# A change to a kernel

A Trainium2 kernel in raw Bass. Each change is traced through the code before it is run; then its result is given, and at the end why.

## The inputs

From the reference program:

~~~python
kernel_name = 'mk_adj_preln_d2_adj_r2_7977ea'
_drawn_inputs = setup_inputs
def setup_inputs(seed: int=0):
    np.random.seed(seed)
    _w = jnp.asarray
    def _rec_inputs():
        import jax
        import jax.numpy as jnp
        _gk = jax.random.key(seed)
        x = -0.0005207 + 1.001 * jax.random.normal(jax.random.fold_in(_gk, 1), (8192, 128), jnp.float32)
        _a = jax.random.bernoulli(jax.random.fold_in(_gk, 2), 0.000976562, (8192, 8192))
        adj = _a.astype(jnp.int32)
        return (x, adj)
    x, adj = _rec_inputs()
    def _L0_gnn_setup():
        import jax, jax.numpy as jnp
        import numpy as np
        N, D, H = (4096, 128, 128)
        KEEP_RATIO = 0.5
        TEMP = 1.0
        COS_EPS = 0.0001
        NEG = -9000000000000000.0
        def _cos_normalize(x):
            n = jnp.linalg.norm(x, axis=-1, keepdims=True)
            return x / jnp.maximum(n, COS_EPS)
        key = jax.random.key(seed)
        k1, k2, k3, k4 = jax.random.split(key, 4)
        features = jax.random.normal(k1, (N, D), dtype=jnp.float32)
        adj = jax.random.randint(k2, (N, N), 0, 2, dtype=jnp.int32)
        Wq = jax.random.normal(k3, (H, D), dtype=jnp.float32) * 0.001
        Wk = jax.random.normal(k4, (H, D), dtype=jnp.float32) * 0.001
        return {'features': features, 'adj': adj, 'Wq': Wq, 'Wk': Wk}
    _L0_gnn_all = _L0_gnn_setup()
    _L0_gnn_in = {k: v for k, v in _L0_gnn_all.items() if k in ('Wq', 'Wk')}
    del _L0_gnn_all
    def _L1_gnn_setup():
        import jax, jax.numpy as jnp
        import numpy as np
        N = 4096
        D_IN = 128
        D_OUT = 128
        NEG_INF = -9000000000000000.0
        key = jax.random.key(seed)
        k1, k2, k3, k4 = jax.random.split(key, 4)
        node_features = jax.random.normal(k1, (N, D_IN), dtype=jnp.float32)
        adjacency_matrix = jax.random.randint(k2, (N, N), 0, 2, dtype=jnp.int32)
        W = jax.random.normal(k3, (D_OUT, D_IN), dtype=jnp.float32) / np.sqrt(D_IN)
        b_W = jnp.zeros((D_OUT,), dtype=jnp.float32)
        a_vec = jax.random.normal(k4, (2 * D_OUT,), dtype=jnp.float32) / np.sqrt(2 * D_OUT)
        b_a = jnp.zeros((1,), dtype=jnp.float32)
        return {'node_features': node_features, 'adjacency_matrix': adjacency_matrix, 'W': W, 'b_W': b_W, 'a_vec': a_vec, 'b_a': b_a}
    _L1_gnn_all = _L1_gnn_setup()
    _L1_gnn_in = {k: v for k, v in _L1_gnn_all.items() if k in ('W', 'b_W', 'a_vec', 'b_a')}
    del _L1_gnn_all
    return {'x': x, 'adj': adj, 'L0_gnn_Wq': _L0_gnn_in['Wq'], 'L0_gnn_Wk': _L0_gnn_in['Wk'], 'L1_gnn_W': _L1_gnn_in['W'], 'L1_gnn_b_W': _L1_gnn_in['b_W'], 'L1_gnn_a_vec': _L1_gnn_in['a_vec'], 'L1_gnn_b_a': _L1_gnn_in['b_a']}
def setup_inputs(seed=0):
    import zlib
    import numpy as np
    out = dict(_drawn_inputs(seed))
    spreads = {'L1_gnn_b_W': (0.0, 0.1)}
    factors = {}
    for name, (base, spread) in spreads.items():
        noise = np.random.default_rng([zlib.crc32(name.encode()), seed]).standard_normal(out[name].shape)
        drawn = base * np.exp(spread * noise) if base else spread * noise
        out[name] = jnp.asarray(drawn.astype(out[name].dtype))
    for name, factor in factors.items():
        out[name] = (out[name] * factor).astype(out[name].dtype)
    return out
~~~

## The kernel

This version passes the check below. Parts that the changes do not touch are left out, as marked.

~~~python
import concourse.bass as bass
from concourse import mybir
from contextlib import ExitStack
class Chain:
    def __init__(self, eng, sem):
        self.eng, self.sem, self.at, self.n = eng, sem, 0, 0
    def __call__(self, instruction):
        self.n += 1
        instruction.then_inc(self.sem, 1)
        self.eng.wait_ge(self.sem, self.at + self.n)
    def add(self, instruction):
        self.n += 1
# ... lines 13 to 17 left out
        self.start, self.first, self.per = self.at + self.n, first, per
        self.at, self.n = self.start + (i - first) * per, 0
    def ended(self, end):
        assert self.n == self.per, (self.n, self.per)
        self.at, self.n = self.start + (end - self.first) * self.per, 0
def peel(eng, link, first, end, body):
    before = link.n if link else 0
    body(first, True)
    per = link.n - before if link else 0
    with eng.Fori(first + 1, end) as i:
# ... lines 28 to 30 left out
    if link:
        link.ended(end)
def adjacency_layers(nc, x, adj, wq, wk, w, b_w, a_vec, b_a, out):
    fp32, fp16, bf16, i32, fp8 = mybir.dt.float32, mybir.dt.float16, mybir.dt.bfloat16, mybir.dt.int32, mybir.dt.float8e4
    ALU, ACT, AX = mybir.AluOpType, mybir.ActivationFunctionType, mybir.AxisListType
    N, D = x.shape
    P = 128
# ... lines 38 to 49 left out
    S, K = 24, 5
    QT, C = 8, 27
    NQ = T // QT
    SPAN = ((0, 4), (2, 8), (5, 11), (8, 14), (12, 18), (15, 21), (18, 24), (21, 27))
    GIVEN = (range(0, 4), range(4, 8), range(8, 11), range(11, 14), range(14, 18), range(18, 21), range(21, 24), range(24, 27))
    SETS = ((range(0, 2), range(2, 4)), (range(4, 6), range(6, 8)), (range(8, 11),), (range(11, 14),),
            (range(14, 16), range(16, 18)), (range(18, 21),), (range(21, 24),), (range(24, 27),))
    MOST, WIDE = 4, 6 * P
    SLOTS = K + MOST
    PAIRED = [(end - first) for first, end in SPAN]
    AT1, MASKS1 = 8, 10
    GR1, CR1 = 7, 28
    RN, ONE = D, D + 1
    ROW = D + 2
    CODE, ID, OFF, REC = D, D + S, D + S + 1, D + S + 2
# ... lines 65 to 84 left out
    def block_rows_of(tab, t, n):
        b, s = divmod(t, TB)
        return tab[1 + b * TB * P:1 + (b + 1) * TB * P, :].rearrange("(p s) c -> p s c", s=TB)[:, s:s + n, :]
    ctx = ExitStack()
    with ctx:
        def sb(name, shape, dt=fp32):
            return ctx.enter_context(nc.sbuf_tensor(name, shape, dt))
        def sem(name):
            return ctx.enter_context(nc.semaphore(name))
        ident, below, iota = sb("ident", [P, P]), sb("below", [P, P]), sb("iota", [P, WIDE], fp16)
# ... lines 95 to 98 left out
        edge_at = sb("edge_at", [P, C])
# ... lines 100 to 109 left out
        idx_own, idx_shared = sb("idx_own", [P, T, K], i32), sb("idx_shared", [P, NQ, C], i32)
# ... lines 111 to 165 left out
        expo.append(keyi[:, :].rearrange("p (a s) -> p a s", a=2))
# ... lines 167 to 170 left out
        ps = [ctx.enter_context(nc.psum_tensor(f"ps{i}", [P, 512], fp32))[:, :] for i in range(8)]
        keys_ps = ps[0:2]
        pv_ps, E_ps, second_ps, off_ps = ps[2:4], ps[4:6], ps[6], ps[7]
        off0_ps = ps[2]
        def spread(a, n):
            return a.unsqueeze(2).to_broadcast([P, a.shape[1], n])
        def repeat(a, n):
            return a.unsqueeze(1).to_broadcast([P, n, a.shape[1]])
# ... lines 179 to 187 left out
        def loads_sync(sp):
# ... lines 189 to 192 left out
            for k, m in enumerate((wq, wk, w)):
# ... lines 194 to 206 left out
            for p, tab in enumerate((tab0, tab1)):
                sp.dma_start(tab[0:1, :], edge_row[:, p, :]).then_inc(s_edge, 16)
        def constants_gpsimd(pool):
            link = Chain(pool, s_cpool)
            link(nc.gpsimd.memset(ident[:, :], 0.0))
            nc.gpsimd.affine_select(out=ident[:, :], in_=ident[:, :], compare_op=ALU.not_equal,
# ... lines 213 to 224 left out
            nc.gpsimd.iota(edge_at[:, :], [[P, C]], base=K, channel_multiplier=1,
# ... lines 226 to 233 left out
        def weights_tensor(pe):
            pe.wait_ge(s_const, 2)
            pe.wait_ge(s_w, 128)
            nc.tensor.transpose(ps[3][:, 0:D], wraw[:, 0:D], ident[:, :])
            nc.tensor.transpose(ps[3][:, D:2 * D], wraw[:, D:2 * D], ident[:, :])
            nc.tensor.matmul(ps[3][:, 2 * D:3 * D], wraw[:, D:2 * D], wraw[:, 0:D], start=True, stop=True).then_inc(s_wt, 1)
            nc.tensor.transpose(ps[7][:, 0:D], wraw[:, 2 * D:3 * D], ident[:, :])
            nc.tensor.matmul(ps[7][:, D:D + 2], wraw[:, 2 * D:3 * D], avec[:, :], start=True, stop=True)
            nc.tensor.matmul(ps[7][:, 2 * D:3 * D], column[0:1, 0:1].to_broadcast([1, P]), brow[0:1, 0:D], start=True, stop=True)
            pe.wait_ge(s_asum, 1)
            nc.tensor.matmul(ps[7][:, 3 * D:3 * D + 1], bcol[:, 0:1].to_broadcast([P, P]), asum[:, :], start=True, stop=False)
            nc.tensor.matmul(ps[7][:, 3 * D:3 * D + 1], column[0:1, 0:1].to_broadcast([1, P]), brow[0:1, D:D + 1], start=False,
                             stop=True).then_inc(s_wt, 1)
        def constants_vector(dve, link):
# ... lines 248 to 255 left out
            for u in range(QT):
                nc.vector.memset(shift[:, u:u + 1], P * SPAN[u][0] + 0.5).then_inc(s_cdve, 1)
# ... lines 258 to 260 left out
            for b in range(BITS):
                nc.vector.tensor_scalar(fold[:, b, :], ident[:, :], float(1 << (POS + b + ONE8)), None,
                                        ALU.mult).then_inc(s_cdve, 1)
        MADE = 2 + HR + 2 + QT + BITS
        def weights_vector(dve):
# ... lines 266 to 268 left out
            nc.vector.tensor_scalar(proj[:, 0:2 * D], ps[3][:, 0:2 * D], 1.0 / KEEP, None, ALU.mult).then_inc(s_wcopied, 1)
            nc.vector.tensor_scalar(proj[:, 2 * D:3 * D], ps[3][:, 2 * D:3 * D], KEEP ** -2, None,
                                    ALU.mult).then_inc(s_wcopied, 1)
            dve.wait_ge(s_wt, 2)
            nc.vector.tensor_copy(wa[:, :], ps[7][:, 0:ROW]).then_inc(s_wcopied, 1)
            nc.vector.tensor_copy(bias[:, :], ps[7][:, 2 * D:3 * D]).then_inc(s_wcopied, 1)
            nc.vector.tensor_copy(c0[:, :], ps[7][:, 3 * D:3 * D + 1]).then_inc(s_wcopied, 1)
        COPIED = 5
        class Second:
# ... lines 278 to 292 left out
                act.wait_ge(self.var, i + 1)
                if i >= 1:
                    act.wait_ge(self.stats, i)
                nc.scalar.activation(lnv[:, :], mv2[i % 2][:, :, 1], ACT.Ln, bias=eps[:, :]).then_inc(self.root, 1)
                act.wait_ge(self.root, 2 * i + 1)
                nc.scalar.activation(root0[:, :], lnv[:, :], ACT.Exp, scale=-0.5).then_inc(self.root, 1)
            def vector_stats(self, dve, link, i):
                dve.wait_ge(self.root, 2 * i + 2)
                link(nc.vector.tensor_tensor(newton[:, :], root0[:, :], root0[:, :], ALU.mult))
                link(nc.vector.scalar_tensor_tensor(out=newton[:, :], in0=mv2[i % 2][:, :, 1], scalar=EPS, in1=newton[:, :],
                                                    op0=ALU.add, op1=ALU.mult))
                link(nc.vector.tensor_scalar(newton[:, :], newton[:, :], -0.5, 1.5, ALU.mult, ALU.add))
                two = slice(2 * i, 2 * i + 2)
                link(nc.vector.tensor_tensor(rstd_all[:, two], newton[:, :], root0[:, :], ALU.mult))
                nc.vector.scalar_tensor_tensor(out=nb_all[:, two], in0=mv2[i % 2][:, :, 0], scalar=-1.0, in1=rstd_all[:, two],
                                               op0=ALU.mult, op1=ALU.mult).then_inc(self.stats, 1)
            def scalar_h(self, act, i):
                act.wait_ge(self.stats, i + 1)
                if i >= 1:
                    act.wait_ge(self.tr, i)
                for p in range(2):
                    t = 2 * i + p
                    last = nc.scalar.activation(h2[:, p, :], res[:, t, :], ACT.Relu, bias=nb_all[:, t:t + 1],
                                                scale=rstd_all[:, t:t + 1])
                    last.then_inc(self.h, 1)
            def tensor_tr(self, pe, i):
                pe.wait_ge(self.h, 2 * i + 2)
                if i >= 1:
                    pe.wait_ge(self.rows, 2 * i)
                for p in range(2):
                    last = nc.tensor.transpose(second_ps[:, p * D:(p + 1) * D], h2[:, p, :], ident[:, :])
                last.then_inc(self.tr, 1)
            def scalar_hT(self, act, i):
                act.wait_ge(self.tr, i + 1)
                if i >= 1:
                    act.wait_ge(self.pr, i)
                nc.scalar.activation(hT2[:, :], second_ps[:, 0:2 * D], ACT.Copy,
                                     accum_out=hsum[:, i:i + 1]).then_inc(self.hT, 1)
            def tensor_pr(self, pe, i):
                pe.wait_ge(self.hT, i + 1)
                for p in range(2):
                    last = nc.tensor.matmul(second_ps[:, p * 256:p * 256 + ROW], hT2[:, p * D:(p + 1) * D], wa[:, :],
                                            start=True, stop=True)
                last.then_inc(self.pr, 1)
            def scalar_rows(self, act, i):
                act.wait_ge(self.pr, i + 1)
                if i >= 1:
                    act.wait_ge(self.stored, 16 * i)
                got_ps = second_ps.rearrange("p (s c) -> p s c", s=2)
                nc.scalar.activation(tw[:, :, 0:D + 1], got_ps[:, :, 0:D + 1], ACT.Copy).then_inc(self.rows, 1)
                nc.scalar.activation(s1_all[:, 2 * i:2 * i + 2], got_ps[:, :, D + 1], ACT.Identity,
                                     bias=c0[:, :]).then_inc(self.rows, 1)
                act.wait_ge(self.rows, 2 * i + 2)
                act.dma_start(self.rows_at(tab1, 2 * i, 2), tw[:, :, :]).then_inc(self.stored, 16)
            def all_stored(self, eng):
                eng.wait_ge(self.stored, 16 * PAIRS)
        s_var, s_dev, s_n2, s_nrm = sem("t0_variances"), sem("t0_deviations"), sem("t0_norms2"), sem("t0_norms")
        s_ln, s_h, s_tr, s_hT = sem("t0_stats"), sem("t0_h"), sem("t0_transposed"), sem("t0_hT")
        s_qk, s_k, s_sq, s_rows, s_kp = sem("t0_qk"), sem("t0_k"), sem("t0_squares"), sem("t0_rows"), sem("t0_keys")
        s_tst, s_kc, s_res0 = [sem(f"t0_stored_{p}") for p in range(HR)], sem("t0_keys_copied"), sem("t0_residuals")
        s_free, s_n, s_off = sem("keys_free"), sem("spill_counts"), sem("spill_offsets")
        s_took = sem("spill_offsets_taken")
        s_R, s_E, s_Eev, s_idx = sem("owner_mask"), sem("owner_rows"), sem("owner_rows_copied"), sem("shared_idx_written")
        s_own, s_last = sem("own_idx_written"), sem("last_own_gathered")
        s_g = [[sem(f"{tag}_gathered_{q}") for q in range(GR)] for tag in ("own", "spill")]
        s_prod, s_red, s_ex = sem("l0_products"), sem("l0_scores"), sem("l0_weights")
        s_dg, s_W, s_pv, s_fin = sem("l0_diag"), sem("l0_spill_weights"), sem("l0_weighted"), sem("l0_finished")
        s_ch0, s_flagT, s_flag, s_miss = sem("l0_chain"), sem("flag_transposed"), sem("flag_set"), sem("flag_columns")
        second = Second("second", block_rows_of)
        pos[0] = 0
        R1 = [take(WIDE) for _ in range(4)]
        mask = [take(WIDE // 2).bitcast(bf16) for _ in range(MASKS1)]
        sc = [take(K + WIDE) for _ in range(2)]
        WT = [take(WIDE).rearrange("p (s c) -> p s c", c=P) for _ in range(2)]
        outb = [take(D) for _ in range(4)]
        assert pos[0] <= RING * PIECE
        pos[0] = g_at
        GO = [take(K * ROW).rearrange("p (s c) -> p s c", s=K) for _ in range(GR1)]
        GS = take(CR1 * ROW).rearrange("p (s c) -> p s c", s=CR1)
        rest = [h2[:, p, :] for p in range(2)]
# ... lines 373 to 379 stand in the diff
        s_R1 = sem("l1_owner_mask")
        s_go = [*s_g[0], *s_g[1][0:GR1 - GR]]
        go_before = [16 * K * len(range(q, T, GR)) for q in range(GR)]
        go_before[(T - 1) % GR] -= 16 * (K - 3)
        go_before += [16 * sum(len(GIVEN[t % QT]) for t in range(q, T, GR)) for q in range(GR)]
        s_gs = [sem(f"l1_spill_gathered_{u}") for u in range(QT)]
        s_T, s_sc, s_ex1, s_tr1 = sem("l1_edge_scores"), sem("l1_scores"), sem("l1_exp"), sem("l1_weights_transposed")
        s_WT, s_dg1, s_pv1, s_rows1 = sem("l1_spill_weights"), sem("l1_diag"), sem("l1_weighted"), sem("l1_rows")
        s_out = [sem(f"l1_stored_{q}") for q in range(4)]
        def span(t):
            first, end = SPAN[t % QT]
            return first, end - first
        def runs(t):
            g, n = C * (t // QT) + GIVEN[t % QT][0], len(GIVEN[t % QT])
            a = min(n, CR - g % CR)
            return [(0, a, g % CR)] + ([(a, n, 0)] if a < n else [])
        def shared(t, c):
            v = t if c in GIVEN[t % QT] else t - 1
            return v, K + c - GIVEN[v % QT][0], (C * (t // QT) + c) % CR
        def paired(t):
            return sum(PAIRED) * (t // QT) + sum(PAIRED[0:t % QT])
        def sets(t):
            return sum(map(len, SETS)) * (t // QT) + sum(map(len, SETS[0:t % QT]))
        def made(t):
            return 2 * t + sum(len(runs(v)) for v in range(t))
        def red(t):
# ... lines 406 to 416 stand in the diff
        def lists_sync(sp):
            for t in range(T):
                sp.wait_ge(s_rows1, t + 1)
                sp.dma_start(out_b[t // TB, t % TB], outb[t % 4]).then_inc(s_out[t % 4], 16)
            for q in range(4):
                sp.wait_ge(s_out[q], 16 * (T // 4))
        def lists_gpsimd(pool):
            second.all_stored(pool)
            for t in range(T):
                (h, u), q = divmod(t, QT), t % GR1
                if t >= GR1:
                    pool.wait_ge(s_pv1, t - GR1 + 1)
                for c in GIVEN[u]:
                    pool.indirect_dma_start(
                        out=GS[:, (C * h + c) % CR1, :], out_offset=None, in_=tab1,
                        in_offset=bass.IndirectOffsetOnAxis(ap=idx_shared[:, h, c:c + 1], axis=0),
                        bounds_check=None).then_inc(s_gs[u], 16)
                for s in range(K):
                    pool.indirect_dma_start(
                        out=GO[q][:, s, :], out_offset=None, in_=tab1,
                        in_offset=bass.IndirectOffsetOnAxis(ap=idx_own[:, t, s:s + 1], axis=0),
                        bounds_check=None).then_inc(s_go[q], 16)
        def lists_tensor(pe):
            pe.wait_ge(s_hm, 1)
            nc.tensor.matmul(mean_ps[:, 0:D], hmean[:, 0:1].to_broadcast([P, P]), wa[:, 0:D], start=True,
                             stop=True).then_inc(s_mean, 1)
# ... lines 443 to 453 stand in the diff
                p, (first, n) = t % 2, span(t)
                pe.wait_ge(s_ex1, t + 1)
                if t >= 1:
                    pe.wait_ge(s_WT, 2 * t)
                for c in range(n):
                    last = nc.tensor.transpose(WT_ps[c // 4][:, c % 4 * P:(c % 4 + 1) * P],
                                               sc[p][:, K + c * P:K + (c + 1) * P], ident[:, :])
                last.then_inc(s_tr1, 1)
            def weighted(t):
                p, q, h, (first, n) = t % 2, t % GR1, t // QT, span(t)
                pe.wait_ge(s_dg1, t + 1)
                pe.wait_ge(s_WT, 2 * t + 2)
                if t >= 2:
                    pe.wait_ge(s_rows1, t - 1)
                for s in range(K + n):
                    lhs = diag[p][:, s, :] if s < K else WT[p][:, s - K, :]
                    rhs = GO[q][:, s, :] if s < K else GS[:, (C * h + first + s - K) % CR1, :]
                    last = nc.tensor.matmul(out_ps[p][:, 0:ROW], lhs, rhs, start=s == 0, stop=s == K + n - 1)
                last.then_inc(s_pv1, 1)
            edge_scores(0)
            edge_scores(1)
            for t in range(T):
                transposes(t)
                if t + 2 < T:
                    edge_scores(t + 2)
                weighted(t)
        def lists_scalar(act):
            def copy_weights(t):
                p, (first, n) = t % 2, span(t)
                act.wait_ge(s_tr1, t + 1)
                if t >= 2:
                    act.wait_ge(s_pv1, t - 1)
                for b in range(2):
                    m = min(n - 4 * b, 4)
                    if m > 0:
                        last = nc.scalar.copy(WT[p][:, 4 * b:4 * b + m, :],
                                              WT_ps[b][:, 0:m * P].rearrange("p (s c) -> p s c", s=m))
                        last.then_inc(s_WT, 1 if n > 4 else 2)
            def own_weights(t):
                p, (first, n) = t % 2, span(t)
                act.wait_ge(s_sc, t + 1)
                nc.scalar.activation(sc[p][:, 0:K + n * P], sc[p][:, 0:K + n * P], ACT.Exp,
                                     bias=negm[:, p:p + 1]).then_inc(s_ex1, 1)
                act.wait_ge(s_ex1, t + 1)
                if t >= 2:
                    act.wait_ge(s_pv1, t - 1)
                for s in range(K):
                    last = nc.scalar.activation(diag[p][:, s, :], ident[:, :], ACT.Copy, scale=sc[p][:, s:s + 1])
                last.then_inc(s_dg1, 1)
            for t in range(AT1):
                masks1_scalar(act, t)
            for t in range(T + 1):
                if t >= 1:
                    copy_weights(t - 1)
                if t < T:
                    own_weights(t)
                if t + AT1 < T:
                    masks1_scalar(act, t + AT1)
        def lists_vector(dve):
            link = Chain(dve, s_ch1)
            def finish(t):
                p = t % 2
                link(nc.vector.scalar_tensor_tensor(out=rest[p], in0=meanb[:, :], scalar=none_all[:, t:t + 1],
                                                    in1=res[:, t, :], op0=ALU.mult, op1=ALU.add))
                link.add(nc.vector.tensor_tensor(rest[p], rest[p], bias[:, :], ALU.add))
                dve.wait_ge(s_pv1, t + 1)
                d = share[:, p:p + 1]
                link(nc.vector.tensor_scalar(d, out_ps[p][:, ONE:ONE + 1], none_all[:, t:t + 1], None, ALU.add))
                link(nc.vector.reciprocal(d, d))
                link(nc.vector.tensor_tensor(d, d, some_all[:, t:t + 1], ALU.mult))
                if t >= 4:
                    dve.wait_ge(s_out[t % 4], 16 * (t // 4))
                nc.vector.scalar_tensor_tensor(out=outb[t % 4], in0=out_ps[p][:, 0:D], scalar=d, in1=rest[p],
                                               op0=ALU.mult, op1=ALU.add).then_inc(s_rows1, 1)
            dve.wait_ge(second.hT, PAIRS)
            nc.vector.tensor_reduce(hmean[:, :], hsum[:, :], AX.X, ALU.add).then_inc(s_hm, 1)
            dve.wait_ge(s_mean, 1)
            link(nc.vector.tensor_scalar(meanb[:, :], mean_ps[:, 0:D], 1.0 / N, None, ALU.mult))
            for t in range(T):
                p, q, (first, n) = t % 2, t % GR1, span(t)
                s1 = s1_all[:, t:t + 1]
                m = mask[t % MASKS1]
                dve.wait_ge(s_T, t + 1)
                dve.wait_ge(s_R1, 2 * t + 2)
                if t >= 2:
# ... lines 539 to 552 stand in the diff
                link(nc.vector.scalar_tensor_tensor(out=whole, in0=whole, scalar=LEAK, in1=whole, op0=ALU.mult,
                                                    op1=ALU.max))
                link(nc.vector.tensor_reduce(negm[:, p:p + 1], whole, AX.X, ALU.max))
                nc.vector.tensor_scalar(negm[:, p:p + 1], negm[:, p:p + 1], -1.0, None, ALU.mult).then_inc(s_sc, 1)
                if t >= 2:
                    finish(t - 2)
            finish(T - 2)
            finish(T - 1)
        pos[0] = 0
        wide = take(N)
        e_d = take(N)
        adj_d = e_d.bitcast(i32)
        e_t = e_d.rearrange("p (t c) -> p t c", t=T)
        feat = take(T * ROW).rearrange("p (t c) -> p t c", t=T)
        e_c, pT = [take(512) for _ in range(2)], [take(512) for _ in range(2)]
        kT, own_d, out_d = take(D), take(D), take(D)
        CH = N // 512
        NL = 8
        class Dense:
            def __init__(self, tag, over):
                self.over = over
                self.feat, self.row = sem(f"{tag}_feat"), sem(f"{tag}_row")
                self.wide_ps, self.wide, self.adj = sem(f"{tag}_wide_ps"), sem(f"{tag}_wide"), sem(f"{tag}_adj")
                if over:
                    self.stored = sem(f"{tag}_stored")
                else:
                    self.x, self.own, self.kept = sem(f"{tag}_x"), sem(f"{tag}_own"), sem(f"{tag}_keys_kept")
                    self.k_ps, self.kT = sem(f"{tag}_k_ps"), sem(f"{tag}_kT")
                self.scores, self.exp, self.masked = sem(f"{tag}_scores"), sem(f"{tag}_exp"), sem(f"{tag}_masked")
                self.blocks, self.blocks_sb, self.summed = sem(f"{tag}_blocks"), sem(f"{tag}_blocks_sb"), sem(f"{tag}_summed")
                self.rows, self.chain = sem(f"{tag}_rows"), sem(f"{tag}_chain")
            def sync(self, sp):
                tab = tab1 if self.over else tab0
                if not self.over:
                    for b in range(NB):
                        sp.dma_start(kp_tab[b * TB * P:(b + 1) * TB * P, :].rearrange("(p s) c -> p s c", s=TB),
                                     owner[:, b * TB:(b + 1) * TB, 0:D]).then_inc(self.kept, 16)
                    sp.wait_ge(self.kept, 16 * NB)
                    for b in range(NL):
                        sp.dma_start(res[:, b * 8:(b + 1) * 8, :], x_t[:, b * 8:(b + 1) * 8, :]).then_inc(self.x, 16)
                for b in range(NL):
                    sp.dma_start(feat[:, b * 8:(b + 1) * 8, :], rows_of(tab, b * 8, 8)).then_inc(self.feat, 16)
                if self.over:
                    sp.dma_start(e_d[0:1, :], tab1[1:N + 1, D:D + 1].rearrange("n o -> o n"),
                                 allow_slow_non_contiguous=True).then_inc(self.row, 16)
                sp.wait_ge(self.wide, CH)
                kp_t = kp_tab.rearrange("(t p) c -> t p c", p=P)
                def tile(t, first):
                    if not first:
                        sp.wait_ge(self.rows, t)
                    sp.dma_start(adj_d, adj_t[bass.ds(t, 1)].rearrange("o p c -> (o p) c")).then_inc(self.adj, 16)
                    if self.over:
                        sp.wait_ge(self.rows, t + 1)
                        sp.dma_start(out_t[bass.ds(t, 1)].rearrange("o p c -> (o p) c"), out_d).then_inc(self.stored, 16)
                    else:
                        sp.dma_start(own_d, kp_t[bass.ds(t, 1)].rearrange("o p c -> (o p) c")).then_inc(self.own, 16)
                peel(sp, None, 0, T, tile)
                sp.wait_ge(self.rows, T)
                if self.over:
                    sp.wait_ge(self.stored, 16 * T)
            def tensor(self, pe):
                pe.wait_ge(self.row, 16 if self.over else NL)
                for c in range(CH):
                    if c >= 2:
                        pe.wait_ge(self.wide, c - 1)
                    if self.over:
                        last = nc.tensor.matmul(ps[c % 2], column[0:1, 0:1].to_broadcast([1, P]), e_d[0:1, c * 512:(c + 1) * 512], start=True, stop=True)
                    else:
                        for s in range(4):
                            last = nc.tensor.transpose(ps[c % 2][:, s * P:(s + 1) * P], e_t[:, 4 * c + s, :], ident[:, :])
                    last.then_inc(self.wide_ps, 1)
                pe.wait_ge(self.wide, CH)
                pe.wait_ge(self.feat, 16 * NL)
                def tile(t, first):
                    if not self.over:
                        pe.wait_ge(self.own, 16 * (t + 1))
                        nc.tensor.transpose(ps[7][:, 0:P], own_d, ident[:, :]).then_inc(self.k_ps, 1)
                        pe.wait_ge(self.kT, t + 1)
                        for c in range(CH):
                            if not first or c >= 4:
                                pe.wait_ge(self.exp, CH * t + c - 3)
                            nc.tensor.matmul(ps[c % 4], kT, wide[:, c * 512:(c + 1) * 512], start=True,
# ... lines 635 to 637 left out
                    def add_up(c):
                        pe.wait_ge(self.blocks_sb, CH * t + c + 1)
                        for s in range(4):
                            last = nc.tensor.matmul(ps[6][:, 0:D], pT[c % 2][:, s * P:(s + 1) * P], feat[:, 4 * c + s, 0:D],
                                                    start=c == 0 and s == 0, stop=c == CH - 1 and s == 3)
                        last.then_inc(self.summed, 1)
                    for c in range(CH):
                        pe.wait_ge(self.masked, t + 1 if self.over else CH * t + c + 1)
                        for s in range(4):
                            a = c * 512 + s * P
                            last = nc.tensor.transpose(ps[4 + c % 2][:, s * P:(s + 1) * P], e_d[:, a:a + P], ident[:, :])
# ... lines 649 to 654 left out
            def scalar(self, act):
                def tile(t, first):
# ... lines 657 to 659 left out
                    else:
                        for c in range(CH):
# ... lines 662 to 664 left out
                            nc.scalar.activation(e_c[c % 2], ps[c % 4], ACT.Exp).then_inc(self.exp, 1)
                    for c in range(CH):
# ... lines 667 to 669 left out
                        nc.scalar.copy(pT[c % 2], ps[4 + c % 2]).then_inc(self.blocks_sb, 1)
                peel(act, None, 0, T, tile)
                act.wait_ge(self.rows, T)
            def vector(self, dve):
# ... lines 674 to 680 left out
                for c in range(CH):
                    dve.wait_ge(self.wide_ps, c + 1)
                    nc.vector.tensor_copy(wide[:, c * 512:(c + 1) * 512], ps[c % 2]).then_inc(self.wide, 1)
# ... lines 684 to 689 left out
                def first_layer(t, first):
                    dve.wait_ge(self.k_ps, t + 1)
                    nc.vector.tensor_copy(kT, ps[7][:, 0:P]).then_inc(self.kT, 1)
# ... lines 693 to 706 left out
                    nc.vector.scalar_tensor_tensor(out=row(res, t), in0=ps[6][:, 0:D], scalar=den_d, in1=row(res, t),
                                                   op0=ALU.mult, op1=ALU.add).then_inc(self.rows, 1)
                def second_layer(t, first):
                    s1 = s1_all[:, bass.ds(t, 1)]
# ... lines 711 to 713 left out
                    link(nc.vector.tensor_scalar(e_d, e_d, s1, None, ALU.add))
# ... lines 715 to 723 left out
                    nc.vector.scalar_tensor_tensor(out=out_d, in0=ps[6][:, 0:D], scalar=den_d, in1=row(res, t),
# ... lines 725 to 768 left out
        def lag(t):
            return next(n for end, n in LAGS if t < end)
# ... lines 771 to 779 left out
        with nc.Block() as block:
# ... lines 781 to 789 left out
            def _(pool):
# ... lines 791 to 804 left out
                def gather_own(t, first, end, landed):
                    pool.wait_ge(s_own, t // 2 + 1)
                    for s in range(first, end):
# ... lines 808 to 811 left out
                def gather_shared(t):
                    pool.wait_ge(s_idx, t + 1)
                    for c in GIVEN[t % QT]:
                        pool.indirect_dma_start(
                            out=Gc[:, (C * (t // QT) + c) % CR, :], out_offset=None, in_=tab0,
# ... lines 817 to 829 left out
            def _(pe):
                def transposes(b):
# ... lines 832 to 834 left out
                    for s in range(TB):
                        last = nc.tensor.transpose(ps[2 + 4 * (b % 2)][:, s * D:(s + 1) * D], hst[b % HR][:, s, 0:D],
                                                   ident[:, :])
                    last.then_inc(s_tr, 1)
                def project(b):
# ... lines 840 to 842 left out
                    for f in range(2):
                        if b >= 1:
                            pe.wait_ge(s_sq, 2 * (b - 1) + f + 1)
                        for s in range(2):
                            last = nc.tensor.matmul(ps[4 + f][:, s * 256:(s + 1) * 256], hT[b % 2][:, 2 * f + s, :],
# ... lines 848 to 851 left out
                    for s in range(TB):
                        last = nc.tensor.matmul(ps[3 + 4 * (b % 2)][:, s * D:(s + 1) * D], hT[b % 2][:, s, :],
                                                proj[:, 2 * D:3 * D], start=True, stop=True)
                    last.then_inc(s_k, 1)
                def folds(t, first=0, end=PIECES):
# ... lines 857 to 860 left out
                    for f in range(first, end):
# ... lines 862 to 868 left out
                def offsets(to, i):
# ... lines 870 to 872 left out
                    for v in range(u + 1):
                        last = nc.tensor.matmul(to, column[:, 0:1].to_broadcast([P, P]), spill[:, q, v:v + 2],
                                                start=False, stop=v == u)
                    last.then_inc(s_off, 1)
                def owners(t):
# ... lines 878 to 880 left out
                    for g, chunks in enumerate(SETS[t % QT], sets(t)):
                        if g >= 2:
                            pe.wait_ge(s_Eev, g - 1)
                        for k, c in enumerate(chunks):
                            of = [w for w in (t, t + 1) if w <= v and c in range(*SPAN[w % QT])]
                            for w in of:
                                at = c - SPAN[w % QT][0]
                                last = nc.tensor.matmul(E_ps[g % 2][:, k * REC:(k + 1) * REC], R[w % 2][:, at * P:(at + 1) * P],
                                                        owner[:, w, :], start=w == of[0], stop=w == of[-1])
                        last.then_inc(s_E, 1)
                def weighted(t):
# ... lines 892 to 896 left out
                    for j in range(n):
                        v, s, e = shared(t, SPAN[t % QT][0] + j)
# ... lines 899 to 903 left out
                def weighted_last(t):
# ... lines 905 to 907 left out
                    for j in range(n):
                        v, s, e = shared(t, SPAN[t % QT][0] + j)
                        nc.tensor.matmul(pv_ps[p][:, 0:ROW], W[p][j], Gc[:, e, :], start=j == 0, stop=False)
                    for part, (a, b) in enumerate(((0, 3), (3, K))):
# ... lines 912 to 958 left out
                nc.tensor.matmul(keys_ps[0][0:1, 0:P], st[:, 4:5], ident[:, :], start=True, stop=True).then_inc(s_flagT, 1)
# ... lines 960 to 973 left out
            def _(act):
# ... lines 975 to 984 left out
                def copy_hT(b):
# ... lines 986 to 988 left out
                    nc.scalar.copy(hT[b % 2], ps[2 + 4 * (b % 2)].rearrange("p (s c) -> p s c", s=TB)).then_inc(s_hT, 1)
                def squares(b):
                    for f in range(2):
# ... lines 992 to 994 left out
                        nc.scalar.activation(qksq[b % 2][:, 4 * f:4 * f + 4, :],
                                             ps[4 + f].rearrange("p (s c) -> p s c", s=4), ACT.Square).then_inc(s_sq, 1)
                def copy_keys(b):
                    act.wait_ge(s_k, b + 1)
                    nc.scalar.copy(owner[:, TB * b:TB * b + TB, 0:D],
                                   ps[3 + 4 * (b % 2)].rearrange("p (s c) -> p s c", s=TB)).then_inc(s_kc, 1)
# ... lines 1001 to 1014 left out
                def copy_owners(t):
                    if t >= GR:
                        act.wait_ge(s_W, paired(t - GR + 1))
                    for g, chunks in enumerate(SETS[t % QT], sets(t)):
                        act.wait_ge(s_E, g + 1)
                        n, e = len(chunks), (C * (t // QT) + chunks[0]) % CR
                        of = E_ps[g % 2][:, 0:n * REC].rearrange("p (s c) -> p s c", s=n)
                        a = min(n, CR - e)
                        last = nc.scalar.copy(Ec[:, e:e + a, :], of[:, 0:a, :])
                        if a < n:
                            last = nc.scalar.copy(Ec[:, 0:n - a, :], of[:, a:n, :])
                        last.then_inc(s_Eev, 1)
                def scores(t, first, end):
                    p, q = t % 2, t % GR
                    for s in range(first, end):
                        if s in (0, 3):
                            act.wait_ge(s_prod, made(t) + 1 + s // 3)
                        if s >= K:
                            for k, (a, b, e) in enumerate(runs(t)):
# ... lines 1034 to 1042 left out
                def slots(t):
                    return K + len(GIVEN[t % QT])
# ... lines 1045 to 1050 left out
                def diags(t):
# ... lines 1052 to 1054 left out
                    for s in range(K):
                        last = nc.scalar.activation(diag[t % DR][:, s, :], ident[:, :], ACT.Copy, scale=weight[t % 4][:, s:s + 1])
# ... lines 1057 to 1114 left out
                def last_scores(t, first, end, n):
                    act.wait_ge(s_prod, made(t) + n)
                    for s in range(first, end):
                        if s < K:
                            norm_of = G[t % GR][:, s, RN:RN + 1]
                        else:
                            norm_of = Gc[:, shared(t, GIVEN[t % QT][s - K])[2], RN:RN + 1]
                        nc.scalar.activation(prod[t % 2][:, s, :], prod[t % 2][:, s, :], ACT.Copy, scale=norm_of,
                                             accum_out=score[t % 2][:, s:s + 1]).then_inc(s_red, 1)
                def last_exps(t, first, end, had, n):
# ... lines 1125 to 1128 left out
                    nc.scalar.activation(weight[t % 4][:, first:end], score[t % 2][:, first:end], ACT.Exp).then_inc(s_ex, 1)
                def last_diags(t, first, end, n):
                    act.wait_ge(s_ex, t + n)
                    act.wait_ge(s_pv, t - DR + 1)
                    for s in range(first, end):
                        last = nc.scalar.activation(diag[t % DR][:, s, :], ident[:, :], ACT.Copy, scale=weight[t % 4][:, s:s + 1])
# ... lines 1135 to 1163 left out
            def _(dve):
# ... lines 1165 to 1213 left out
                def decode(i):
# ... lines 1215 to 1218 left out
                    sub = link.add(nc.vector.tensor_tensor(left[0], flat, wi[:, :], ALU.subtract))
# ... lines 1220 to 1222 left out
                    for r in range(ROUNDS):
# ... lines 1224 to 1229 left out
                        if r < ROUNDS - 1:
                            link.wait(bit)
                            sub = link.add(nc.vector.tensor_tensor(left[r + 1], left[r], tbit[r][:, :].bitcast(fp32),
                                                                   ALU.subtract))
# ... lines 1234 to 1241 left out
                def compact(i):
# ... lines 1243 to 1262 left out
                    of = spill[:, q, 1 + u:3 + u]
                    nc.vector.tensor_scalar(of, cnt_all[:, two], -float(K), 0.0, ALU.add, ALU.max).then_inc(s_n, 1)
# ... lines 1265 to 1268 left out
                    link.add(nc.vector.tensor_scalar(reach[:, two], of, -0.5 * OUT, 0.5 * OUT, ALU.mult, ALU.add))
                    link.add(nc.vector.scalar_tensor_tensor(out=middle[:, two], in0=of, scalar=-0.5, in1=shift[:, u:u + 2],
                                                            op0=ALU.mult, op1=ALU.add))
                def offsets(of, i):
                    two = slice(2 * i, 2 * i + 2)
                    dve.wait_ge(s_off, i + 1)
                    link(nc.vector.tensor_copy(owner[:, two, OFF], of))
                    nc.vector.tensor_tensor(middle[:, two], middle[:, two], of, ALU.subtract).then_inc(s_took, 1)
                def select(t):
                    h = t // QT
                    dve.wait_ge(s_Eev, sets(t + 1))
                    for a, b, e in runs(t):
                        c, f = GIVEN[t % QT][0] + a, e + b - a
                        link.add(nc.vector.tensor_tensor(sel[:, a:b], edge_at[:, c:c + b - a], Ec[:, e:f, OFF], ALU.subtract))
                    n = len(GIVEN[t % QT])
# ... lines 1284 to 1289 left out
                    c = GIVEN[t % QT][0]
# ... lines 1291 to 1308 left out
                def spill_weights(t):
# ... lines 1310 to 1313 left out
                    for j in range(PAIRED[t % QT]):
                        v, s, e = shared(t, SPAN[t % QT][0] + j)
# ... lines 1316 to 1354 left out
                for t in range(-1, T):
# ... lines 1356 to 1380 left out
                    if t == T - 2:
# ... lines 1382 to 1391 left out
                        for u in range(QT):
                            link.add(nc.vector.tensor_scalar(checks[:, 3 + u:4 + u], checks[:, 3 + u:4 + u],
                                                             float(P * SPAN[u][1]), None, ALU.is_gt))
                            link.add(nc.vector.tensor_scalar(checks[:, 3 + QT + u:4 + QT + u], checks[:, 3 + QT + u:4 + QT + u],
                                                             float(P * SPAN[u][0]), None, ALU.is_lt))
                        for c, bound in enumerate((float(HALF) - 1, 0.0, 0.0)):
# ... lines 1398 to 1401 left out
                def last_own_products(t, first, end, landed, n):
                    dve.wait_ge(landed, n)
                    nc.vector.tensor_tensor(prod[t % 2][:, first:end, :], G[t % GR][:, first:end, 0:D],
                                            repeat(owner[:, t, 0:D], end - first), ALU.mult).then_inc(s_prod, 1)
# ... lines 1406 to 1426 left out
def kernel(**inputs):
# ... lines 1428 to 1433 left out
    for name in _INS:
        a = _np.ascontiguousarray(inputs[name])
        arrays[f"in_{name}_dram"] = a
        args.append(nc.dram_tensor(f"in_{name}_dram", a.shape, _mybir.dt.from_np(a.dtype), kind="ExternalInput").ap())
    for i, (shape, dtype) in enumerate(_OUTS):
        dt = _mybir.dt.from_np(_np.dtype(dtype))
        args.append(nc.dram_tensor(f"out_{i}_dram", shape, dt, kind="ExternalOutput").ap())
# ... lines 1441 to 1443 left out
~~~

## The check

Each version is built for the chip and then run in the instruction-level simulator with its race detector on. The run must end, and the outputs must be finite and agree with the reference within bounds. A version can fail by a data race, a semaphore race, a deadlock, NaN or inf, wrong values, a read of memory that it has not written, or a refusal by the build. The simulator fills memory that was never written with NaN and refuses most reads of bytes that still belong to an earlier tile.

## Change 1, to the kernel above

~~~diff
--- before.py
+++ after.py
@@ -373,7 +373,7 @@
         ends = cand[:, :, :, :].rearrange("p a r s -> p (a r s)")[:, 0:T].rearrange("p (q u) -> p q u", u=QT)
         assert pos[0] - g_at <= (GR * K + CR) * ROW + CR * REC
         negm, share = sb("negm", [P, 2]), sb("share", [P, 2])
-        T_ps, WT_ps, out_ps = (ps[0], ps[7]), ps[2:4], ps[4:6]
+        T_ps, WT_ps, out_ps = (ps[0], ps[7], ps[1], ps[6]), ps[2:4], ps[4:6]
         mean_ps = ps[5]
         s_taken = sem("l1_edge_scores_taken")
         s_hm, s_mean, s_ch1 = sem("mean_h"), sem("mean_row"), sem("l1_chain")
@@ -406,11 +406,23 @@
             return K * t + C * (t // QT) + GIVEN[t % QT][0]
         def spilled(t):
             return 16 * sum(len(GIVEN[v % QT]) for v in range(t % GR, t + 1, GR))
+        TR = 16
+        def pieces(t):
+            (h, u), out = divmod(t, QT), []
+            for j, c in enumerate(range(*SPAN[u])):
+                e = (C * h + c) % TR
+                if out and e % 4 and e == out[-1][2] + out[-1][1] - out[-1][0]:
+                    out[-1][1] = j + 1
+                else:
+                    out.append([j, j + 1, e])
+            return out
+        def taken(t):
+            return sum(len(pieces(v)) for v in range(t))
         def masks1_scalar(act, t):
             first, n = span(t)
             r, m = R1[t % 4][:, 0:n * P], mask[t % MASKS1][:, 0:n * P]
             if t >= MASKS1:
-                act.wait_ge(s_taken, 2 * (t - MASKS1 + 1))
+                act.wait_ge(s_taken, taken(t - MASKS1 + 1))
             nc.scalar.activation(r, iota[:, 0:n * P], ACT.Abs, bias=middle[:, t:t + 1]).then_inc(s_R1, 1)
             act.wait_ge(s_R1, 2 * t + 1)
             nc.scalar.activation(m, r, ACT.Relu, bias=reach[:, t:t + 1], scale=OUT).then_inc(s_R1, 1)
@@ -443,11 +455,12 @@
             def edge_scores(t):
                 (h, u), (first, n) = divmod(t, QT), span(t)
                 pe.wait_ge(s_gs[u], 16 * len(GIVEN[u]) * (h + 1))
-                if t >= 1:
-                    pe.wait_ge(s_taken, 2 * t)
-                for c in range(n):
-                    last = nc.tensor.matmul(T_ps[c // 4][:, c % 4 * P:(c % 4 + 1) * P],
-                                            GS[:, (C * h + first + c) % CR1, D:D + 1].to_broadcast([P, P]), ident[:, :],
+                if t >= 2:
+                    pe.wait_ge(s_taken, taken(t - 1))
+                for c in GIVEN[u]:
+                    e = (C * h + c) % TR
+                    last = nc.tensor.matmul(T_ps[e // 4][:, e % 4 * P:(e % 4 + 1) * P],
+                                            GS[:, (C * h + c) % CR1, D:D + 1].to_broadcast([P, P]), ident[:, :],
                                             start=True, stop=True)
                 last.then_inc(s_T, 1)
             def transposes(t):
@@ -539,14 +552,11 @@
                     dve.wait_ge(s_tr1, t - 1)
                     dve.wait_ge(s_dg1, t - 1)
                 link.wait(link.n)
-                for b in range(2):
-                    w = min(n - 4 * b, 4) * P
-                    if w > 0:
-                        a = K + 4 * b * P
-                        last = nc.vector.scalar_tensor_tensor(out=sc[p][:, a:a + w], in0=T_ps[b][:, 0:w], scalar=s1,
-                                                              in1=m[:, 4 * b * P:4 * b * P + w], op0=ALU.add, op1=ALU.subtract)
-                        last.then_inc(s_taken, 1 if n > 4 else 2)
-                dve.wait_ge(s_taken, 2 * t + 2)
+                for a, b, e in pieces(t):
+                    of = T_ps[e // 4][:, e % 4 * P:(e % 4 + b - a) * P]
+                    nc.vector.scalar_tensor_tensor(out=sc[p][:, K + a * P:K + b * P], in0=of, scalar=s1,
+                                                   in1=m[:, a * P:b * P], op0=ALU.add, op1=ALU.subtract).then_inc(s_taken, 1)
+                dve.wait_ge(s_taken, taken(t + 1))
                 dve.wait_ge(s_go[q], go_before[q] + 16 * K * (t // GR1 + 1))
                 link(nc.vector.tensor_scalar(sc[p][:, 0:K], GO[q][:, 0:K, D], s1, None, ALU.add))
                 whole = sc[p][:, 0:K + n * P]
~~~

### Trace

1. The hunks, in order.
- Hunk 1: `T_ps` grows from (ps[0], ps[7]) to (ps[0], ps[7], ps[1], ps[6]).
- Hunk 2: adds `TR = 16`, `pieces(t)`, `taken(t)`; the ScalarE wait on `s_taken` before reusing `mask[t % MASKS1]` becomes `taken(t - MASKS1 + 1)`.
- Hunk 3: `edge_scores` waits `s_taken >= taken(t - 1)` for t >= 2 instead of `2 * t` for t >= 1, writes only the chunks `GIVEN[u]`, into slot e = (27h + c) % 16, bank `e // 4`, columns `e % 4 * P`.
- Hunk 4: VectorE reads `T_ps` piece by piece into `sc[p]`, one `s_taken` increment per piece, and waits `taken(t + 1)`.

2. Sizes. N = 8192 and P = 128; `NL = 8` loads of 8 tiles give T = 64, NQ = 8. The ring has 16 slots of 128 fp32 columns, four per 512-column bank. Each matmul output stays in one bank; operands and engines are as before, with VectorE taking one PSUM input and `m` from SBUF.

3. `pieces` for h = 0, where e = c % 16, breaking wherever e % 4 == 0.
- t=0: SPAN 0..3, slots 0-3, 1 piece.
- t=1: 2..7, slots 2-3, 4-7, 2 pieces.
- t=2: 5..10, slots 5-7, 8-10, 2.
- t=3: 8..13, slots 8-11, 12-13, 2.
- t=4: 12..17, slots 12-15, 0-1, 2.
- t=5: 15..20, slots 15, 0-3, 4, 3.
- t=6: 18..23, slots 2-3, 4-7, 2.
- t=7: 21..26, slots 5-7, 8-10, 2.
So taken = 0, 1, 3, 5, 7, 9, 12, 14, 16 for t = 0..8. The j ranges tile 0..n, so `sc[p][:, K + a*P:K + b*P]` and `m[:, a*P:b*P]` cover the same columns as the old loop, chunk first+j at column j·P.

4. Is every slot written before it is read? Tile t reads SPAN[u], which lies inside GIVEN[u-1] and GIVEN[u]: u=1 reads 2..7 from 0..3 and 4..7, u=5 reads 15..20 from 14..17 and 18..20, u=0 reads only its own 0..3. VectorE waits `dve.wait_ge(s_T, t + 1)`, raised by the last matmul of `edge_scores(t)`. The Trainium skill, TensorE page, states that matmuls start and finish in program order, so those of t-1 are done as well. The global chunk 27h + c fixes the slot on both sides. Written before read in every tile.

5. The gather wait. `pe.wait_ge(s_gs[u], 16 * len(GIVEN[u]) * (h + 1))` covers exactly the chunks now read from `GS`. GpSimd refills a `GS` slot after `s_pv1 >= t - GR1 + 1`, and `weighted` follows `edge_scores` on PE; the set read only shrank, so that wait still suffices.

6. Is a slot overwritten while still needed? `edge_scores(t)` waits until the pieces of tiles 0..t-2 are done, so only tile t-1 can still be reading (tile t waits on `s_T`). Global chunks from SPAN[t-1] start to GIVEN[t] end: t=1: 0..7; t=2: 2..10; t=3: 5..13; t=4: 8..17; t=5: 12..20; t=6: 15..23; t=7: 18..26; t=8: 21..30. At most 10 chunks, under 16, so no byte is both read and written. At t=63, h=7: tile 62 reads 207..212 (slots 15, 0-4), the write is 213..215 (slots 5-7). Bytes disjoint again.

7. Disjoint bytes, but the same bank? Run the PE order: `edge_scores(0)`, `edge_scores(1)`, `transposes(0)`, `edge_scores(2)`, `weighted(0)`, `transposes(1)`, `edge_scores(3)`.
- `edge_scores(1)` writes slots 4-7 (ps[7]); tile 0 reads ps[0]. Apart.
- `edge_scores(2)` writes slots 8-10 (ps[1]); tile 1 reads ps[0], ps[7]. Apart.
- `edge_scores(3)` writes slots 11, 12, 13: slot 11 is `T_ps[2]` = ps[1], columns 384:512. Tile 2 reads slots 8-10, ps[1] columns 0:384, all 128 partitions.

8. What orders the slot-11 matmul against tile 2's read of ps[1]? PE has waited `s_taken >= taken(2)` = 3, which is tiles 0 and 1 only. `transposes(1)` waited `s_ex1 >= 2` and `s_WT >= 2`; `weighted(0)` waited `s_dg1 >= 1`. All of these follow from tiles 0 and 1. `s_gs[3]` comes from GpSimd, which at t=3 < GR1 waits on no compute. On the other side, tile 2 on VectorE waits `s_T >= 3`, `s_R1 >= 6`, `s_tr1 >= 1`, `s_dg1 >= 1`, none of which follows `edge_scores(3)`. Neither access precedes the other. The Trainium skill, PSUM page, states that a TensorE write and a VectorE read on one bank and quadrant collide even at disjoint columns, with wrong data for the reader, and that the guard must be by bank. The old wait `2 * t` finished tile t-1 before PE touched the banks; the new wait dropped that tile. This is an unordered PSUM bank conflict.

9. It recurs. t=4 writes slots 14, 15 (ps[6]) while tile 3 reads 12-13 in ps[6]; t=5 writes 2-3 (ps[0]) while tile 4 reads 0-1; t=6 writes 5-7 (ps[7]) while tile 5 reads slot 4; t=8 writes slot 11 while tile 7 reads 8-10; t=63 writes 5-7 while tile 62 reads slot 4. Both engines become free for these steps at about the same time, after tile t-2's scores.

10. `start=True` in a shared bank. Each matmul is a group of one, clears bits only and overwrites its own columns; neighbouring slots keep their data.

11. The new banks. ps[1] is `keys_ps[1]` and ps[6] is `second_ps`. `edge_scores` waits on `s_gs`, whose gathers follow `second.all_stored(pool)`; each store follows `act.wait_ge(self.rows, 2 * i + 2)`, the last reader of `second_ps`. That closes ps[6]. The readers of `keys_ps` and the block boundaries are left out. `WT_ps`, `out_ps` and `mean_ps` stay in ps[2:6], disjoint from the ring.

12. Semaphore counts. All `s_taken` increments come from VectorE, one per piece, and every wait value is a tile boundary. ScalarE at t=8 waits taken(1) = 1, tile 0's read of `mask[0]`; at t=63, taken(56). The rewrite of `R1[t % 4]` follows the Relu of t-4 through the `s_R1` waits between them. The new waits of ScalarE and PE look back to earlier tiles, VectorE's looks back to its own pieces already issued, and the PE one is weaker than before, so no cycle forms. `dve.wait_ge(s_taken, taken(t + 1))` still guards the read of `whole`.

13. Weighing. Shapes, counts and values trace correctly and no byte is shared, so no deadlock, NaN or unwritten read follows from the printed lines. One fault stands on every schedule as an ordering gap: the matmul of `edge_scores(3)` into ps[1] against tile 2's `scalar_tensor_tensor` read of that bank, repeated on most later tiles. The forecast is a data race by PSUM bank conflict; a pass would need the detector to track PSUM by byte alone.

Verdict before the run: it fails with a data race (chance of passing: 14 in 100).

### Result

The version failed with a data race.

~~~text
PsumBankConflict: PSUM bank conflict (core 0): PE WRITE(ps1) and the earlier DVE READ(ps1) both use PSUM bank 1, partitions 0-31, and nothing orders them: the earlier instruction is DVE instruction #3120 and engine PE is only synchronized with DVE instructions through #3118.
Prior Instruction I-22504 : DVE TensorScalarPtr out=[dt.float32@arena_set+7301:[[31074, 128], [1, 384]]] in=[dt.float32@ps1_set:[[512, 128], [1, 384]], dt.float32@s1_all_set+2:[[64, 128], [1, 1]], dt.bfloat16@arena_set+8064:[[62148, 128], [1, 384]]] op0=AluOpType.add reverse0=False op1=AluOpType.subtract reverse1=False apply_transpose=False is_tensor_scalar_addr=False is_scalar_tensor_tensor=True is_tensor_tensor_scan=False negate_second_output=False  update:S[l1_edge_scores_taken]++1
Current Instruction I-9202 :  PE Matmult wait:S[l1_edge_scores_taken]>=3 out=[dt.float32@ps1_set+384:[[512, 128], [1, 128]]] in=[dt.float32@ident_set:[[128, 128], [1, 128]], dt.float32@arena_set+28252:[[31074, 128], [0, 128]]] start_tensor_calc=True stop_tensor_calc=True tile_size=(128, 128) tile_position=(0, 0) 
~~~

## Trying a fix

Steps 7 and 8 already found this: `edge_scores(3)` writes ps1 from column 384 after `s_taken` >= 3, while tile 2's unordered read, DVE #3120, covers columns 0:384. The wait must include the pieces of tile t-1 in any bank about to be written, which also mends step 9's cases.

~~~diff
--- before.py
+++ after.py
@@ -457,5 +457,7 @@
                 pe.wait_ge(s_gs[u], 16 * len(GIVEN[u]) * (h + 1))
                 if t >= 2:
-                    pe.wait_ge(s_taken, taken(t - 1))
+                    banks = {(C * h + c) % TR // 4 for c in GIVEN[u]}
+                    clear = [k + 1 for k, (a, b, e) in enumerate(pieces(t - 1)) if e // 4 in banks]
+                    pe.wait_ge(s_taken, taken(t - 1) + max(clear, default=0))
                 for c in GIVEN[u]:
                     e = (C * h + c) % TR
~~~

At t=3 the wait becomes 3 + 2 = 5, so both pieces of tile 2 precede the slot-11 matmul. VectorE takes pieces in order, so the last one in a shared bank covers the earlier ones; t=2 and t=7 share none. The count never exceeds `taken(t)`, the order of the old wait, so no cycle is expected. The remaining risk is ps[6], first written at t=3, and left-out readers. Chance of passing: 88 in 100.

The patched version passed the check.

The pass confirms that tile t-1's pieces in the banks about to be written were the missing order, and bears out the forecast; it was not run on a chip. The patch cures the fault and keeps the ring, the single scoring per chunk and the overlap where banks differ, as at t=2 and t=7. Given up is the overlap with pieces up to the last one in a shared bank. Nothing was raised at ps[6].

## Why change 1 failed

The rule is per bank and quadrant, not per column. The message applies it, and the Trainium skill, PSUM page, states it too: a TensorE write and a VectorE read collide there even on different columns, so a chip on which the two accesses overlap in time would report a collision and could read wrong data. The earlier passing kernel was protected by `2 * t`, which finished tile t-1 first.

The trace in hindsight. The forecast was right, and steps 7 and 8 decided it. One detail in step 12 is false: `MASKS1` is 10 (`AT1` is 8), so ScalarE first waits on `s_taken` at t=10, for taken(1) = 1 before reusing `mask[0]`, not at t=8, and at t=63 it waits for taken(54), not taken(56). The slip does not touch the bank conflict or the verdict. The recurrences in step 9 were not reached by the failing run, which stopped at the first conflict; the wait of the patched version orders them too. The result settles the doubt in step 13: the detector does not track PSUM by byte alone. Step 11 left the readers of `keys_ps` open as left-out lines; the patched version also uses ps[1] and ps[6], and the simulator raised nothing there.

To carry over. When a change packs PSUM results into a ring of column slots and loosens the TensorE wait by a tile, list the bank each write lands in against the banks that tiles not yet waited for still read; disjoint columns in one bank and quadrant still need a semaphore between the engines.
